# A change to a kernel

A Trainium2 kernel in Tile for eight cores. Each change is traced through the code before it is run; then its result is given, and at the end why.

## The inputs

From the reference program:

~~~python
kernel_name = 'mk_conv_preact_d2_conv_nhwc64_f3f681'
_drawn_inputs = setup_float32
def setup_float32(seed: int = 0):
    np.random.seed(seed)
    _w = jnp.asarray
    def _rec_inputs():
        import jax
        import jax.numpy as jnp
        _gk = jax.random.key(0)
        x = -0.000125 + 0.9999 * jax.random.normal(jax.random.fold_in(_gk, 1), (8, 256, 256, 64), jnp.float32)
        return x
    x = _rec_inputs()
    def _L0_conv_setup():
        import jax, jax.numpy as jnp
        import numpy as np
        N, R, C_IN, C_OUT, MODES = (8, 256, 64, 64, 16)
        key = jax.random.key(0)
        k1, k2, k3, k4, k5 = jax.random.split(key, 5)
        std = 1.0 / (C_IN * C_OUT) * np.sqrt(2.0)
        return {'X': jax.random.normal(k1, (N, R, R, C_IN), dtype=jnp.float32), 'W_res': jax.random.normal(k2, (C_IN, C_OUT), dtype=jnp.float32) / np.sqrt(C_IN), 'b_res': jax.random.normal(k3, (C_OUT,), dtype=jnp.float32) * 0.01, 'fw0': jax.random.normal(k4, (C_IN, C_OUT, MODES, MODES, 2), dtype=jnp.float32) * std, 'fw1': jax.random.normal(k5, (C_IN, C_OUT, MODES, MODES, 2), dtype=jnp.float32) * std}
    _L0_conv_all = _L0_conv_setup()
    _L0_conv_in = {k: v for k, v in _L0_conv_all.items() if k in ('W_res', 'b_res', 'fw0', 'fw1', )}
    del _L0_conv_all
    def _L1_conv_setup():
        import jax, jax.numpy as jnp
        import numpy as np
        M0F, M0B, M1 = (16, 16, 17)
        key = jax.random.key(0)
        k1, k2, k3 = jax.random.split(key, 3)
        X = jax.random.normal(k1, (16, 128, 128, 64), dtype=jnp.float32)
        kernel_re = jax.random.uniform(k2, (32, 17, 64, 64), dtype=jnp.float32)
        kernel_im = jax.random.uniform(k3, (32, 17, 64, 64), dtype=jnp.float32)
        return {'X': X, 'kernel_re': kernel_re, 'kernel_im': kernel_im}
    _L1_conv_all = _L1_conv_setup()
    _L1_conv_in = {k: v for k, v in _L1_conv_all.items() if k in ('kernel_re', 'kernel_im', )}
    del _L1_conv_all
    return {
        "x": x,
        "L0_conv_W_res": _L0_conv_in["W_res"],
        "L0_conv_b_res": _L0_conv_in["b_res"],
        "L0_conv_fw0": _L0_conv_in["fw0"],
        "L0_conv_fw1": _L0_conv_in["fw1"],
        "L1_conv_kernel_re": _L1_conv_in["kernel_re"],
        "L1_conv_kernel_im": _L1_conv_in["kernel_im"],
    }
def setup_float32(seed=0):
    import zlib
    import numpy as np
    out = dict(_drawn_inputs(seed))
    spreads = {}
    factors = {'L0_conv_b_res': 8.0, 'L0_conv_fw0': 64.0, 'L0_conv_fw1': 64.0}
    for name, (base, spread) in spreads.items():
        noise = np.random.default_rng([zlib.crc32(name.encode()), seed]).standard_normal(out[name].shape)
        drawn = base * np.exp(spread * noise) if base else spread * noise
        out[name] = jnp.asarray(drawn.astype(out[name].dtype))
    for name, factor in factors.items():
        out[name] = (out[name] * factor).astype(out[name].dtype)
    return out
def setup_inputs():
    return {k: jnp.asarray(v).astype(jnp.bfloat16) for k, v in setup_float32(0).items()}
~~~

## The kernel

This version passes the check below.

~~~python
import numpy as np
import ml_dtypes
from concourse import mybir, bass
from concourse.libnrt import PhysicalAddress, get_dma_mask_from_physical, logical_to_physical_core_id
G8 = [list(range(8))]
BF = mybir.dt.bfloat16
F32 = mybir.dt.float32
I32 = mybir.dt.int32
NLAND = 3
ALU = mybir.AluOpType
ACT = mybir.ActivationFunctionType
TH = 2.0 * np.pi / 256.0
NK = 17
POS = [ky // 2 if ky % 2 == 0 else 9 + ky // 2 for ky in range(NK)]
N_TOT = 65536.0
def input_shard_spec():
    e = ("core_a", "core_b", "hbm")
    return {
        "x": ("core_a", ("core_b", "hbm"), None, None),
        "L0_conv_fw0": (None, None, e, None, None),
        "L0_conv_fw1": (None, None, e, None, None),
        "L1_conv_kernel_re": (e, None, None, None),
        "L1_conv_kernel_im": (e, None, None, None),
    }
def _consts():
    p = np.arange(128)
    wp = np.arange(128)
    ky = np.arange(NK)
    g = np.zeros((128, 2, 3, NK))
    for wh in range(2):
        ph = TH * np.outer(wh * 128 + wp, ky)
        g[:, wh, 0] = np.sin(ph)
        g[:, wh, 1] = np.cos(ph)
        g[:, wh, 2] = -np.sin(ph)
    g2 = np.zeros((128, 128))
    for k in range(NK):
        al = (1.0 if k == 0 else 2.0) / N_TOT
        g2[2 * POS[k]] = al * np.cos(TH * k * wp)
        g2[2 * POS[k] + 1] = -al * np.sin(TH * k * wp)
    eye = np.eye(64)
    z = np.zeros((64, 64))
    mI = np.eye(128)
    mT = np.block([[z, -eye], [eye, z]])
    mD = np.block([[eye, z], [z, -eye]])
    mS = np.block([[z, eye], [eye, z]])
    sh = np.concatenate([g.reshape(128, -1), g2, mI, mT.T, mD.T, mS.T], axis=1)
    cores = []
    fcores = []
    for r in range(8):
        q, grp = r % 4, r // 4
        h = p // 2
        wh = p % 2
        H = 64 * q + h
        f1 = np.zeros((128, 2, NK, 2))
        for k in range(NK):
            for w_ in range(2):
                m = (wh == w_)
                f1[m, w_, k, 0] = np.cos(TH * k * H[m])
                f1[m, w_, k, 1] = np.sin(TH * k * H[m])
        inv = []
        for layer in range(2):
            I1 = np.zeros((128, 128))
            for par in range(2):
                sg = np.where((wh == 1) & (par == 1), -1.0, 1.0)
                for d in range(8):
                    for s in range(4):
                        if layer == 0:
                            kx = [2 * d, 2 * d + 1, 2 * d - 16, 2 * d - 15][s]
                        else:
                            e = 4 * d + s
                            kx = e if e < 16 else e - 32
                        row = par * 64 + (d * 4 + s) * 2
                        I1[row] = sg * np.cos(TH * kx * H)
                        I1[row + 1] = -sg * np.sin(TH * kx * H)
            inv.append(I1)
        a1 = (mI.T, mT.T) if r < 4 else (mD.T, mS.T)
        cores.append(np.concatenate([f1.reshape(128, -1), inv[0], inv[1], a1[0], a1[1]], axis=1))
        f = np.zeros((128, 8))
        f[:, grp] = 1.0
        if r == 0:
            f[:64, 2:4] = -N_TOT
            f[64:, 4:6] = -N_TOT
            f[:, 6] = N_TOT
        fcores.append(f)
    pm = ((p[:, None] % 64) // 2 == (p[None, :] % 64) // 2) / 131072.0
    sgn = np.where(p % 2 == 1, -1.0, 1.0).reshape(128, 1)
    fsh = np.concatenate([pm, np.eye(128), sgn], axis=1)
    bf = ml_dtypes.bfloat16
    return (sh.astype(bf), np.concatenate(cores, 0).astype(bf),
            fsh.astype(np.float32), np.concatenate(fcores, 0).astype(np.float32))
def kernel(tc, ins, outs):
    nc = tc.nc
    x, out = ins["x"], outs[0]
    c_sh, c_co, c_fs, c_fc = _consts()
    d_sh = nc.inline_tensor(c_sh, name="c_sh")
    d_co = nc.inline_tensor(c_co, name="c_co")
    d_fs = nc.inline_tensor(c_fs, name="c_fs")
    d_fc = nc.inline_tensor(c_fc, name="c_fc")
    from contextlib import ExitStack
    with ExitStack() as es:
        sb = es.enter_context(tc.sbuf_pool(name="sb", bufs=1))
        xp = es.enter_context(tc.sbuf_pool(name="xp", bufs=3))
        X = [None] * 4
        sh = sb.tile([128, c_sh.shape[1]], BF, name="sh")
        co = sb.tile([128, c_co.shape[1]], BF, name="co")
        fs = sb.tile([128, c_fs.shape[1]], F32, name="fs")
        fc = sb.tile([128, c_fc.shape[1]], F32, name="fc")
        Gm = sh[:, 0:102].rearrange("p (a f) -> p a f", a=2)
        G2 = sh[0:34, 102:230]
        cI, cT, cD, cS = [sh[:, 230 + 128 * i:230 + 128 * (i + 1)] for i in range(4)]
        F1 = co[:, 0:68]
        I1 = [co[:, 68 + 128 * i:68 + 128 * (i + 1)] for i in range(2)]
        L1m = [co[:, 324 + 128 * i:324 + 128 * (i + 1)] for i in range(2)]
        Pm = fs[:, 0:128]
        idf = fs[:, 128:256]
        sgn = fs[0:34, 256:257]
        gmask = fc[:, 0:2]
        dcm = fc[:, 2:6].rearrange("p (t s) -> p t s", t=2)
        ident = cI
        zz = sb.tile([128, 512], BF, name="zz")
        nc.vector.memset(zz[:], 0.0)
        nc.scalar.dma_start(out=sh[:], in_=d_sh[:, :])
        X[0] = xp.tile([128, 128, 64], BF, name="X", tag="X")
        x0src = x[0].rearrange("h (a w) c -> (h a) w c", a=2)
        for i in range(4):
            nc.sync.dma_start(out=X[0][:, 32 * i:32 * i + 32, :], in_=x0src[:, 32 * i:32 * i + 32, :])
        pid_a = nc.scalar.partition_id()
        pid = nc.sync.partition_id()
        nc.scalar.dma_start(out=co[:], in_=d_co[bass.ds(pid_a * 128, 128), :])
        nc.scalar.dma_start(out=fs[:], in_=d_fs[:, :])
        nc.scalar.dma_start(out=fc[:], in_=d_fc[bass.ds(pid_a * 128, 128), :])
        Wp0 = sb.tile([128, 2, NK, 2, 64], BF, name="Wp0")
        KT = sb.tile([128, 2, NK, 2, 64], BF, name="KT")
        Wb = sb.tile([65, 128], BF, name="Wb")
        Wd = sb.tile([128, 2, 64], BF, name="Wd")
        dcr = sb.tile([65, 8], BF, name="dcr")
        Zr = sb.tile([34, 2, 8, 4, 2, 64], BF, name="Zr")
        wk = es.enter_context(tc.sbuf_pool(name="wk", bufs=1))
        wk2 = es.enter_context(tc.sbuf_pool(name="wk2", bufs=2))
        sm = es.enter_context(tc.psum_pool(name="sm", bufs=6))
        gpp = es.enter_context(tc.psum_pool(name="gpp", bufs=1))
        dmp = gpp.tile([128, 512], F32, name="dmp", tag="dmp")
        es.enter_context(tc.manual_schedule())
        NOSYNC = mybir.DependencyInfo(mybir.DependencyClass.Sync, mybir.DependencyReason.DATA)
        gate = {}
        def xload(u, dep=None, parts=range(4)):
            src = x[u].rearrange("h (a w) c -> (h a) w c", a=2)
            for i in parts:
                d = nc.sync.dma_start(out=X[u][:, 32 * i:32 * i + 32, :], in_=src[:, 32 * i:32 * i + 32, :])
                if dep is not None:
                    tc.add_manual_dep(d.ins, dep.ins.name, NOSYNC, reason="gate")
        def evac(i, o, a):
            if i % 2:
                nc.vector.tensor_copy(o, a)
            else:
                nc.scalar.copy(o, a)
        def fl(ap):
            return ap.rearrange("p a b -> p (a b)")
        wsb_es = ExitStack()
        wsb = wsb_es.enter_context(tc.sbuf_pool(name="wsb", bufs=1))
        wt = {}
        def wload():
            nc.sync.dma_start(out=Wb[0:64, 0:64], in_=ins["L0_conv_W_res"][:, :])
            nc.sync.dma_start(out=Wb[64:65, 0:64], in_=ins["L0_conv_b_res"].rearrange("(a c) -> a c", a=1))
            nc.sync.dma_start(out=Wd[0:64, 0, :], in_=ins["L0_conv_W_res"][:, :])
            nc.sync.dma_start(out=Wd[64:128, 1, :], in_=ins["L0_conv_W_res"][:, :])
            for a in range(2):
                Nt = wsb.tile([128, 4100], BF, name="Nt%d" % a)
                wt[a] = Nt
                src = ins["L0_conv_fw%d" % a].rearrange("i o j k r -> i (o j k r)")
                nc.sync.dma_start(out=Nt[0:64, 1:4097], in_=src)
                nc.sync.dma_start(out=Nt[64:128, 0:4096], in_=src)
            Kn = wsb.tile([128, 2 * NK, 2, 64], BF, name="Kn")
            wt["K"] = Kn
            for ri, nm in enumerate(("re", "im")):
                kv = ins["L1_conv_kernel_" + nm].rearrange("(a b) y i j -> b i a y j", a=2)
                for b in range(2):
                    for a in range(2):
                        nc.sync.dma_start(out=Kn[64 * b:64 * b + 64, a * NK:(a + 1) * NK, ri, :], in_=kv[b, :, a])
        def wrepack():
            nc.vector.memset(Wp0[:, :, 16], 0.0)
            nc.vector.memset(dcr[:], 0.0)
            nc.vector.tensor_copy(dcr[64:65, 0:2], fc[64:65, 6:7].to_broadcast([1, 2]))
            for a in range(2):
                v = wt[a][:, 1:4097].rearrange("p (o j k r) -> p o j k r", o=64, j=2, k=16)[:, :, :, :, 0]
                for j in range(2):
                    (nc.vector.tensor_copy if a else nc.scalar.copy)(Wp0[:, a, 0:16, j, :].rearrange("p k o -> p o k"), v[:, :, j, :])
        def wprep():
            yield ("wait", 20.0)
            KTv = KT[:].rearrange("p a k b i -> p (a k) (b i)")
            for n0 in range(0, 34, 8):
                nn = min(8, 34 - n0)
                pt = sm.tile([128, 8, 128], BF, name="pt", tag="sm")
                for n in range(nn):
                    nc.tensor.transpose(pt[:, n, :], wt["K"][:, n0 + n, :, :].rearrange("p r j -> p (r j)"), ident)
                evac(n0 // 8, KTv[:, n0:n0 + nn, :], pt[:, 0:nn, :])
                yield ("pe", 0.6)
            wsb_es.close()
            gate["land"] = es.enter_context(tc.sbuf_pool(name="lp", bufs=NLAND))
        def gram(u, gp, t):
            for j in range(8):
                i = 8 * t + j
                ch = fl(X[u][:, 2 * i:2 * i + 2, :])
                nc.tensor.matmul(gp[:], ch, ch, start=(i == 0), stop=(i == 63))
        def xtr(u, xT, t):
            pt = sm.tile([128, 8, 128], BF, name="xtp", tag="sm")
            for j in range(8):
                i = 8 * t + j
                nc.tensor.transpose(pt[:, j, :], fl(X[u][:, 2 * i:2 * i + 2, :]), ident)
            evac(t, xT[:, 8 * t:8 * t + 8, :], pt[:])
        def fwd(u, layer, gp):
            Xu = X[u]
            yield ("acq", "A")
            A = wk2.tile([128, 68, 64], BF, name="A", tag="A")
            st = wk2.tile([128, 2], F32, name="st", tag="st")
            for i, c0 in enumerate(range(0, 64, 7)):
                n = min(7, 64 - c0)
                ps = sm.tile([128, 7, 68], F32, name="fps", tag="sm")
                for o_ in range(n):
                    nc.tensor.matmul(ps[:, o_, :], Xu[:, :, c0 + o_], F1, start=True, stop=True)
                evac(i, A[:, :, c0:c0 + n], ps[:, 0:n, :].rearrange("p c j -> p j c"))
                if c0 == 0:
                    gj = wk.tile([128, 128], F32, name="gj", tag="gj")
                    nc.vector.scalar_tensor_tensor(gj[:], gp[:], 1.0, idf, ALU.mult, ALU.mult, accum_out=st[:, 1:2])
                yield ("pe", 0.068 * n)
            yield ("rel", "G")
            yield ("wait", 0.7)
            S1 = wk2.tile([128, 8, 104], F32, name="S1", tag="S1")
            S1v = S1[:, :, 0:102].bitcast(BF).rearrange("p d (j f) -> p d j f", j=4)
            for t in range(2):
                pp = sm.tile([128, 9, 51], F32, name="pp", tag="sm")
                for k in range(9):
                    for wh in range(2):
                        j = wh * 34 + 2 * (8 * t + k)
                        nc.tensor.matmul(pp[:, k, :], fl(A[:, j:j + 2, :]), Gm[:, wh, :], start=(wh == 0), stop=(wh == 1))
                cp = nc.scalar.copy if t else nc.vector.tensor_copy
                if t == 0:
                    nc.vector.tensor_copy(st[:, 0:1], pp[:, 0, 17:18])
                    nc.vector.tensor_copy(S1[:, :, 102:104], st[:].unsqueeze(1).to_broadcast([128, 8, 2]))
                if layer == 0:
                    d0, e0 = (4 * t, 4 - 4 * t)
                    cp(S1v[:, d0:d0 + 4, 0:2, :].rearrange("p d j f -> p d (j f)"), pp[:, 0:8, :].rearrange("p (d j) f -> p d (j f)", j=2))
                    cp(S1v[:, e0:e0 + 4, 2:4, :], pp[:, 8:0:-1, :].rearrange("p (d j) f -> p d j f", j=2))
                else:
                    d0, e0 = (2 * t, 6 - 2 * t)
                    cp(S1v[:, d0:d0 + 2, :, :].rearrange("p d j f -> p d (j f)"), pp[:, 0:8, :].rearrange("p (d j) f -> p d (j f)", j=4))
                    cp(S1v[:, e0:e0 + 2, :, :], pp[:, 8:0:-1, :].rearrange("p (d j) f -> p d j f", j=4))
                yield ("pe", 0.6)
            yield ("rel", "A")
            yield ("acq", "R")
            R = wk2.tile([128, 8, 104], F32, name="R", tag="R")
            with tc.collective(replica_groups=G8, shared_outs=[R[:]], sems=1) as cc:
                (recv,) = cc.sems
                inc = cc.remote_dma_broadcast_einops(R[:], S1[:], remote_sem=recv, rearrange="R p S f -> S p R f")
                w = cc.wait_inc(recv, inc, acquire=[R[:]])
            gate[("R", u, layer)] = (R, w)
        def rsqrt(y, v):
            bits = wk.tile([128, 2], I32, name="bits", tag="bits")
            t = wk.tile([128, 2], F32, name="nt", tag="nt")
            hv = wk.tile([128, 2], F32, name="hv", tag="hv")
            nc.vector.tensor_scalar(bits[:], v[:].bitcast(I32), 1, None, ALU.logical_shift_right)
            nc.vector.tensor_scalar(y[:].bitcast(I32), bits[:], -1, 0x5F3759DF, ALU.mult, ALU.add)
            nc.vector.tensor_scalar(hv[:], v[:], -0.5, None, ALU.mult)
            for _ in range(2):
                nc.vector.tensor_tensor(t[:], y[:], y[:], ALU.mult)
                nc.vector.tensor_tensor(t[:], t[:], hv[:], ALU.mult)
                nc.vector.scalar_tensor_tensor(y[:], t[:], 1.5, y[:], ALU.add, ALU.mult)
        def mix(u, layer):
            R, _ = gate[("R", u, layer)]
            stp = sm.tile([128, 8, 2], F32, name="stp", tag="sm")
            nc.tensor.matmul(stp[:], Pm, R[:, :, 102:104], start=True, stop=True)
            ms = wk.tile([128, 2, 2], F32, name="ms", tag="ms")
            v = wk.tile([128, 2], F32, name="v", tag="v")
            r_ = wk.tile([128, 2], F32, name="r_", tag="r_")
            ng = wk.tile([128, 2, 2], F32, name="ng", tag="ng")
            nc.vector.tensor_reduce(ms[:], stp[:].rearrange("p (s r) f -> p s f r", s=2), mybir.AxisListType.X, ALU.add)
            nc.vector.tensor_tensor(v[:], ms[:, :, 0], ms[:, :, 0], ALU.mult)
            nc.vector.tensor_tensor(v[:], ms[:, :, 1], v[:], ALU.subtract)
            nc.vector.tensor_scalar(v[:], v[:], 0.0, 1e-5, ALU.max, ALU.add)
            rsqrt(r_, v)
            nc.vector.tensor_tensor(ng[:], dcm, ms[:, :, 0].unsqueeze(1).to_broadcast([128, 2, 2]), ALU.mult)
            up = sm.tile([128, 2, 4, 34], F32, name="up", tag="sm")
            Rv = R[:, :, 0:102].bitcast(BF).rearrange("p (s r) (j f) -> p s r j f", s=2, j=4)
            if layer == 0:
                grp = [(slice(0, 2), cI, cT), (slice(2, 4), cD, cS)]
            else:
                grp = [(slice(0, 4), L1m[0], L1m[1])]
            for sl, m1, m2 in grp:
                n = 0
                for m, f0 in ((m1, 17), (m2, 0)):
                    for r in range(4):
                        nc.tensor.matmul(up[:, :, sl, :], m, Rv[:, :, r, sl, f0:f0 + 34], start=(n == 0), stop=(n == 7))
                        n += 1
            yield ("pe", 1.2)
            yield ("rel", "R")
            Ub = wk2.tile([128, 2, NK, 2, 2, 2], BF, name="Ub", tag="Ub")
            for s in range(2):
                for a in range(2):
                    o = Ub[:, a, :, :, :, s].rearrange("p k b t -> p b t k")
                    i_ = up[:, s, 2 * a:2 * a + 2, :].rearrange("p b (t k) -> p b t k", t=2)
                    if a:
                        nc.vector.tensor_scalar(o, i_, r_[:, s:s + 1], None, ALU.mult)
                    else:
                        nc.scalar.activation(o, i_, ACT.Copy, scale=r_[:, s:s + 1])
            dcv = wk.tile([128, 2, 2], F32, name="dcv", tag="dcv")
            udc = up[:, :, 0, :].rearrange("p s (t k) -> p t s k", t=2)[:, :, :, 0]
            rb = r_[:].unsqueeze(1).to_broadcast([128, 2, 2])
            nc.vector.tensor_tensor(dcv[:], udc, ng[:], ALU.add)
            nc.vector.tensor_tensor(Ub[:, 0, 0, 0, :, :], dcv[:], rb, ALU.mult)
            W2 = None
            if layer == 0:
                nc.vector.tensor_tensor(dcr[0:64, 0:4].rearrange("p (t s) -> p t s", t=2), ng[0:64], r_[0:64].unsqueeze(1).to_broadcast([64, 2, 2]), ALU.mult)
                ro = wk.tile([128, 2], F32, name="ro", tag="ro")
                ro1 = wk.tile([128, 1], F32, name="ro1", tag="ro1")
                nc.vector.scalar_tensor_tensor(ro[:], r_[:], 1.0, gmask, ALU.mult, ALU.mult, accum_out=ro1[:])
                W2 = wk2.tile([128, 2, 64], BF, name="W2", tag="W2")
                nc.vector.tensor_scalar(W2[:], Wd[:], ro1[:], None, ALU.mult)
                gate[("W2", u)] = W2
            yield ("wait", 1.5)
            zp = sm.tile([128, 2, NK, 2, 2, 2], F32, name="zp", tag="sm")
            for a, ky in [(a, ky) for a in (0, 1) for ky in range(NK) if a + ky > 0] + [(0, 0)]:
                if True:
                    wl = (KT if layer else Wp0)[:, a, ky, :, :].rearrange("p b o -> p (b o)")
                    dc = layer == 0 and a == 0 and ky == 0
                    rhs = Ub[:, a, ky, :, :, :].rearrange("p b t s -> p (b t s)")
                    zo = zp[:, a, POS[ky], :, :, :].rearrange("p b t s -> p (b t s)")
                    nc.tensor.matmul(zo, wl, rhs, start=True, stop=not dc)
                    if dc:
                        nc.tensor.matmul(zo, Wb[:], dcr[:], start=False, stop=True)
            yield ("pe", 1.2)
            Z = wk2.tile([128, 2, 2, 2, NK, 2], BF, name="Zs", tag="Zs")
            for b in range(2):
                pr = slice(64 * b, 64 * b + 64)
                zi = zp[pr, :, :, b, :, :].rearrange("p a k t s -> p s (a k) t")
                zo = Z[pr].rearrange("p s v a k t -> p s v (a k) t")
                for s in range(2):
                    evac(b, zo[:, s, 0, :, :], zi[:, s, :, :])
                evac(b, zo[:, :, 1, :, 0], zi[:, :, :, 1])
                evac(b, zo[:, :, 1, :, 1], zi[:, :, :, 0])
            yield ("wait", 1.0)
            zt = sm.tile([34, 2, 2, 2, 128], BF, name="zt", tag="sm")
            for s in range(2):
                for a in range(2):
                    for v_ in range(2):
                        nc.tensor.transpose(zt[:, v_, s, a, :], Z[:, s, v_, a, :, :].rearrange("p k t -> p (k t)"), ident)
            yield ("pe", 0.5)
            S2 = wk.tile([34, 2, 4, 4, 2, 64], BF, name="S2", tag="S2")
            zti = zt[:].rearrange("p v s a (b c) -> p v (s a b) c", b=2)
            nc.scalar.copy(S2[:, :, 0, :, 0, :], zti[:, 0])
            nc.vector.tensor_scalar(S2[:, :, 0, :, 1, :], zti[:, 1], sgn, None, ALU.mult)
            S2v = S2[:].rearrange("p s q j r c -> p s q (j r c)")
            for q_ in range(1, 4):
                for s_ in range(2):
                    (nc.scalar.copy if (q_, s_) in ((1, 0), (3, 1)) else nc.vector.tensor_copy)(S2v[:, s_, q_, :], S2v[:, s_, 0, :])
            S2v = S2v.rearrange("p s q f -> p (s q) f")
            yield ("acq", "Z")
            with tc.collective(replica_groups=G8, shared_outs=[Zr[:]], sems=1) as cc:
                (recv,) = cc.sems
                inc = 0
                for par, (p0, p1) in enumerate(((0, 18), (18, 34))):
                    inc += cc.remote_dma_broadcast_einops(
                        Zr[p0:p1, par].rearrange("p r j i c -> p r (j i c)"), S2v[p0:p1],
                        remote_sem=recv, rearrange="R p S f -> S p R f")
                gate[("Z", u, layer)] = cc.wait_inc(recv, inc, acquire=[Zr[:]])
            yield ("wait", 5.5)
        def inverse(u):
            yield ("acq", "B")
            B = wk.tile([128, 64, 128], BF, name="B", tag="B")
            lw = Zr[:].rearrange("p a r j i c -> p (a r j i) c")
            for t in range(16):
                ps = sm.tile([128, 4, 128], F32, name="ips", tag="sm")
                for j in range(4):
                    nc.tensor.matmul(ps[:, j, :], lw[:, :, 4 * t + j], G2, start=True, stop=True)
                evac(t, B[:, 4 * t:4 * t + 4, :], ps[:])
                yield ("pe", 0.3)
            yield ("rel", "Z")
            yield ("wait", 0.5)
            gate["B"] = B
        def unit(u):
            if u > 0:
                yield ("acq", "X")
                X[u] = xp.tile([128, 128, 64], BF, name="X", tag="X")
                if u == 1:
                    xload(u, None, range(2))
                key = ("R", 0, 0) if u == 1 else (("Z", 0, 0) if u == 2 else ("Z", 1, 0))
                while key not in gate:
                    yield ("poll", 0.5)
                dep = gate[key]
                xload(u, dep[1] if u == 1 else dep, range(2, 4) if u == 1 else range(4))
                yield ("wait", 6.0 if u == 1 else 10.0)
            else:
                yield ("wait", 3.4)
            yield ("acq", "G")
            gp = gpp.tile([128, 128], F32, name="gp", tag="gp")
            for t in range(8):
                gram(u, gp, t)
                yield ("pe", 0.6)
            yield from fwd(u, 0, gp)
            if u == 0:
                wrepack()
            t_e1 = now[0]
            yield ("acq", "T")
            xT = wk.tile([128, 64, 128], BF, name="xT", tag="xT")
            for t in range(8):
                xtr(u, xT, t)
                yield ("pe", 0.55)
            if now[0] < t_e1 + 4.5:
                yield ("wait", t_e1 + 4.5 - now[0])
            yield from mix(u, 0)
            yield from inverse(u)
            yield ("acq", "G")
            B = gate["B"]
            gp = gpp.tile([128, 128], F32, name="gp", tag="gp")
            W2 = fl(gate[("W2", u)][:])
            for c in range(16):
                ps = sm.tile([128, 512], F32, name="mps", tag="sm")
                nc.tensor.matmul(ps[:], I1[0], B[:, :, 8 * c:8 * c + 8].rearrange("p c w -> p w c"), start=True, stop=False)
                for j in range(4):
                    nc.tensor.matmul(ps[:, 128 * j:128 * j + 128], xT[:, 4 * c + j, :], W2, start=False, stop=(j == 3))
                tmp = wk2.tile([128, 512], BF, name="tmp", tag="tmp", bufs=4)
                nc.scalar.activation(tmp[:], ps[:], ACT.Silu)
                xs = fl(X[u][:, 8 * c:8 * c + 8, :])
                nc.vector.tensor_tensor(xs, xs, tmp[:], ALU.add)
                yield ("pe", 0.55)
                if c >= 5 and c % 2 == 1:
                    gram(u, gp, c // 2 - 2)
                    yield ("pe", 0.55)
            yield ("rel", "B")
            yield ("rel", "T")
            for t in (6, 7):
                gram(u, gp, t)
                yield ("pe", 0.6)
            yield from fwd(u, 1, gp)
            yield ("wait", 4.5)
            yield from mix(u, 1)
            yield from inverse(u)
            B = gate["B"]
            for c in range(16):
                xs = fl(X[u][:, 8 * c:8 * c + 8, :])
                ps = sm.tile([128, 512], F32, name="mps", tag="sm")
                pe_add = c % 2 == 1
                nc.tensor.matmul(ps[:], I1[1], B[:, :, 8 * c:8 * c + 8].rearrange("p c w -> p w c"), start=True, stop=not pe_add)
                if pe_add:
                    nc.tensor.matmul(ps[:], ident, xs, start=False, stop=True)
                    nc.scalar.copy(xs, ps[:])
                else:
                    nc.vector.tensor_tensor(xs, xs, ps[:], ALU.add)
                done[u] += 1
                yield ("pe", 0.4)
            yield ("rel", "B")
        done = [0] * 4
        def gather():
            for u in range(4):
                for ch in range(8):
                    while done[u] < 2 * ch + 2:
                        yield ("poll", 0.5)
                    gather_chunk(u, ch)
                    yield ("wait", 5.8)
                yield ("rel", "X")
        def gather_chunk(u, ch):
            lands = [gate["land"].tile([128, 7, 512], BF, name="land%d" % i, tag="land%d" % i) for i in range(2)]
            srcs = [fl(X[u][:, 16 * ch + 8 * i:16 * ch + 8 * i + 8, :]) for i in range(2)]
            with tc.collective(replica_groups=G8, shared_outs=[l[:] for l in lands], sems=2, stream="g", alternate_barrier_sems=True) as cc:
                for arm in tc.SwitchCoreId([mybir.EngineType.Pool], n=128):
                    rank = arm.logical % 8
                    base = arm.logical - rank
                    phys = lambda r: logical_to_physical_core_id(base + r, arm.node_id_4, trn_type="TRN2")
                    root = phys(0)
                    if rank == 0:
                        cc.wait_entry_barrier(synchronizes=[l[:] for l in lands])
                        tot = sum(bin(get_dma_mask_from_physical(phys(r), root)).count("1") for r in range(1, 8))
                        for i in range(2):
                            cc.wait_inc(cc.sems[i], tot, acquire=[lands[i][:]])
                    else:
                        pa = PhysicalAddress.from_phys(root, node_id=arm.node_id_4)
                        for i in range(2):
                            cc.remote_dma(lands[i][:, rank - 1, :], srcs[i], remote_sem=cc.sems[i], pid=pa.pnc, routing_id=pa.rid,
                                          dma_engine_mask=get_dma_mask_from_physical(arm.pa.phys, root))
            with tc.If(pid == 0):
                for i in range(2):
                    c0 = 1024 * ch + 512 * i
                    o0 = out[u].rearrange("(q h) (a w) c -> (h a) q (w c)", q=4, a=2)[:, :, c0:c0 + 512]
                    o1 = out[4 + u].rearrange("(q h) (a w) c -> (h a) q (w c)", q=4, a=2)[:, :, c0:c0 + 512]
                    nc.sync.dma_start(out=o0[:, 0, :], in_=srcs[i])
                    nc.sync.dma_start(out=o0[:, 1:4, :], in_=lands[i][:, 0:3, :])
                    nc.sync.dma_start(out=o1, in_=lands[i][:, 3:7, :])
        nc.gpsimd.memset(Zr[:], 0.0)
        nc.gpsimd.memset(Wb[:], 0.0)
        nc.gpsimd.memset(Wd[:], 0.0)
        wload()
        free = {"A": 2, "R": 2, "Z": 1, "B": 1, "T": 1, "G": 1, "X": 2}
        streams = [[gather(), 0.0, None], [unit(0), 0.0, None], [wprep(), 0.0, None]] + [[unit(u), 0.0, None] for u in (1, 2, 3)]
        t = 0.0
        now = [0.0]
        while streams:
            now[0] = t
            pick = None
            for s in streams:
                if s[2] is not None:
                    if free[s[2]] == 0:
                        continue
                if s[1] <= t + 1e-9:
                    pick = s
                    break
            if pick is None:
                nxt = min(s[1] for s in streams if (s[2] is None or free[s[2]] > 0))
                while t < min(nxt, 85.0) - 0.15:
                    nc.tensor.matmul(dmp[:], zz[:, 0:128], zz[:, 0:512], start=True, stop=True)
                    t += 0.25
                t = max(t, nxt)
                continue
            if pick[2] is not None:
                free[pick[2]] -= 1
                pick[2] = None
            try:
                k, a = next(pick[0])
            except StopIteration:
                streams.remove(pick)
                continue
            if k == "pe":
                t += a
            elif k in ("wait", "poll"):
                pick[1] = t + a
            elif k == "acq":
                pick[2] = a
            elif k == "rel":
                free[a] += 1
~~~

## The check

Each version is built for the chip and then run in the instruction-level simulator with its race detector on. The run must end, and the outputs must be finite and agree with the reference within bounds. A version can fail by a data race, a semaphore race, a deadlock, NaN or inf, wrong values, a read of memory that it has not written, or a refusal by the build. The simulator fills memory that was never written with NaN and refuses most reads of bytes that still belong to an earlier tile. Tile gives a tile its slot at its first write; tiles of one tag take their slots in the order in which the code first writes them, while other ready work may be reordered; a deadlock over slots is found when the kernel is built.

## Change 1, to the kernel above

~~~diff
--- before.py
+++ after.py
@@ -6,7 +6,7 @@
 BF = mybir.dt.bfloat16
 F32 = mybir.dt.float32
 I32 = mybir.dt.int32
-NLAND = 3
+NLAND = 6
 ALU = mybir.AluOpType
 ACT = mybir.ActivationFunctionType
 TH = 2.0 * np.pi / 256.0
@@ -137,9 +137,9 @@
         Zr = sb.tile([34, 2, 8, 4, 2, 64], BF, name="Zr")
         wk = es.enter_context(tc.sbuf_pool(name="wk", bufs=1))
         wk2 = es.enter_context(tc.sbuf_pool(name="wk2", bufs=2))
+        wk3 = es.enter_context(tc.sbuf_pool(name="wk3", bufs=3))
         sm = es.enter_context(tc.psum_pool(name="sm", bufs=6))
-        gpp = es.enter_context(tc.psum_pool(name="gpp", bufs=1))
-        dmp = gpp.tile([128, 512], F32, name="dmp", tag="dmp")
+        gpp = es.enter_context(tc.psum_pool(name="gpp", bufs=2))
         es.enter_context(tc.manual_schedule())
         NOSYNC = mybir.DependencyInfo(mybir.DependencyClass.Sync, mybir.DependencyReason.DATA)
         gate = {}
@@ -170,13 +170,15 @@
                 src = ins["L0_conv_fw%d" % a].rearrange("i o j k r -> i (o j k r)")
                 nc.sync.dma_start(out=Nt[0:64, 1:4097], in_=src)
                 nc.sync.dma_start(out=Nt[64:128, 0:4096], in_=src)
+        def kload(dep):
             Kn = wsb.tile([128, 2 * NK, 2, 64], BF, name="Kn")
             wt["K"] = Kn
             for ri, nm in enumerate(("re", "im")):
                 kv = ins["L1_conv_kernel_" + nm].rearrange("(a b) y i j -> b i a y j", a=2)
                 for b in range(2):
                     for a in range(2):
-                        nc.sync.dma_start(out=Kn[64 * b:64 * b + 64, a * NK:(a + 1) * NK, ri, :], in_=kv[b, :, a])
+                        d = nc.sync.dma_start(out=Kn[64 * b:64 * b + 64, a * NK:(a + 1) * NK, ri, :], in_=kv[b, :, a])
+                        tc.add_manual_dep(d.ins, dep.ins.name, NOSYNC, reason="gate")
         def wrepack():
             nc.vector.memset(Wp0[:, :, 16], 0.0)
             nc.vector.memset(dcr[:], 0.0)
@@ -186,9 +188,13 @@
                 for j in range(2):
                     (nc.vector.tensor_copy if a else nc.scalar.copy)(Wp0[:, a, 0:16, j, :].rearrange("p k o -> p o k"), v[:, :, j, :])
         def wprep():
-            yield ("wait", 20.0)
+            while "K" not in wt:
+                yield ("poll", 0.5)
+            yield ("wait", 14.0)
             KTv = KT[:].rearrange("p a k b i -> p (a k) (b i)")
             for n0 in range(0, 34, 8):
+                yield ("acq", "V")
+                yield ("rel", "V")
                 nn = min(8, 34 - n0)
                 pt = sm.tile([128, 8, 128], BF, name="pt", tag="sm")
                 for n in range(nn):
@@ -197,6 +203,10 @@
                 yield ("pe", 0.6)
             wsb_es.close()
             gate["land"] = es.enter_context(tc.sbuf_pool(name="lp", bufs=NLAND))
+        def need(u):
+            if u:
+                yield ("acq", "V")
+                yield ("rel", "V")
         def gram(u, gp, t):
             for j in range(8):
                 i = 8 * t + j
@@ -215,6 +225,7 @@
             st = wk2.tile([128, 2], F32, name="st", tag="st")
             for i, c0 in enumerate(range(0, 64, 7)):
                 n = min(7, 64 - c0)
+                yield from need(u)
                 ps = sm.tile([128, 7, 68], F32, name="fps", tag="sm")
                 for o_ in range(n):
                     nc.tensor.matmul(ps[:, o_, :], Xu[:, :, c0 + o_], F1, start=True, stop=True)
@@ -255,28 +266,30 @@
                 w = cc.wait_inc(recv, inc, acquire=[R[:]])
             gate[("R", u, layer)] = (R, w)
         def rsqrt(y, v):
-            bits = wk.tile([128, 2], I32, name="bits", tag="bits")
-            t = wk.tile([128, 2], F32, name="nt", tag="nt")
-            hv = wk.tile([128, 2], F32, name="hv", tag="hv")
-            nc.vector.tensor_scalar(bits[:], v[:].bitcast(I32), 1, None, ALU.logical_shift_right)
+            bits = wk3.tile([128, 2], I32, name="bits", tag="bits")
+            t = wk3.tile([128, 2], F32, name="nt", tag="nt")
+            hv = wk3.tile([128, 2], F32, name="hv", tag="hv")
+            nc.vector.tensor_scalar(bits[:], v[:].bitcast(I32), 0x7FFFFFFF, 1, ALU.bitwise_and, ALU.logical_shift_right)
             nc.vector.tensor_scalar(y[:].bitcast(I32), bits[:], -1, 0x5F3759DF, ALU.mult, ALU.add)
-            nc.vector.tensor_scalar(hv[:], v[:], -0.5, None, ALU.mult)
+            nc.vector.tensor_scalar(hv[:], v[:], 0.5, None, ALU.mult)
             for _ in range(2):
                 nc.vector.tensor_tensor(t[:], y[:], y[:], ALU.mult)
                 nc.vector.tensor_tensor(t[:], t[:], hv[:], ALU.mult)
                 nc.vector.scalar_tensor_tensor(y[:], t[:], 1.5, y[:], ALU.add, ALU.mult)
         def mix(u, layer):
+            if u == 0:
+                yield ("acq", "V")
             R, _ = gate[("R", u, layer)]
             stp = sm.tile([128, 8, 2], F32, name="stp", tag="sm")
             nc.tensor.matmul(stp[:], Pm, R[:, :, 102:104], start=True, stop=True)
-            ms = wk.tile([128, 2, 2], F32, name="ms", tag="ms")
-            v = wk.tile([128, 2], F32, name="v", tag="v")
-            r_ = wk.tile([128, 2], F32, name="r_", tag="r_")
-            ng = wk.tile([128, 2, 2], F32, name="ng", tag="ng")
+            ms = wk3.tile([128, 2, 2], F32, name="ms", tag="ms")
+            v = wk3.tile([128, 2], F32, name="v", tag="v")
+            r_ = wk3.tile([128, 2], F32, name="r_", tag="r_")
+            ng = wk3.tile([128, 2, 2], F32, name="ng", tag="ng")
             nc.vector.tensor_reduce(ms[:], stp[:].rearrange("p (s r) f -> p s f r", s=2), mybir.AxisListType.X, ALU.add)
-            nc.vector.tensor_tensor(v[:], ms[:, :, 0], ms[:, :, 0], ALU.mult)
-            nc.vector.tensor_tensor(v[:], ms[:, :, 1], v[:], ALU.subtract)
-            nc.vector.tensor_scalar(v[:], v[:], 0.0, 1e-5, ALU.max, ALU.add)
+            for s_ in range(2):
+                nc.vector.scalar_tensor_tensor(v[:, s_:s_ + 1], ms[:, s_, 0:1], ms[:, s_, 0:1], ms[:, s_, 1:2], ALU.mult, ALU.subtract)
+            nc.vector.tensor_scalar(v[:], v[:], 0.0, 1e-5, ALU.min, ALU.subtract)
             rsqrt(r_, v)
             nc.vector.tensor_tensor(ng[:], dcm, ms[:, :, 0].unsqueeze(1).to_broadcast([128, 2, 2]), ALU.mult)
             up = sm.tile([128, 2, 4, 34], F32, name="up", tag="sm")
@@ -302,7 +315,7 @@
                         nc.vector.tensor_scalar(o, i_, r_[:, s:s + 1], None, ALU.mult)
                     else:
                         nc.scalar.activation(o, i_, ACT.Copy, scale=r_[:, s:s + 1])
-            dcv = wk.tile([128, 2, 2], F32, name="dcv", tag="dcv")
+            dcv = wk3.tile([128, 2, 2], F32, name="dcv", tag="dcv")
             udc = up[:, :, 0, :].rearrange("p s (t k) -> p t s k", t=2)[:, :, :, 0]
             rb = r_[:].unsqueeze(1).to_broadcast([128, 2, 2])
             nc.vector.tensor_tensor(dcv[:], udc, ng[:], ALU.add)
@@ -310,8 +323,8 @@
             W2 = None
             if layer == 0:
                 nc.vector.tensor_tensor(dcr[0:64, 0:4].rearrange("p (t s) -> p t s", t=2), ng[0:64], r_[0:64].unsqueeze(1).to_broadcast([64, 2, 2]), ALU.mult)
-                ro = wk.tile([128, 2], F32, name="ro", tag="ro")
-                ro1 = wk.tile([128, 1], F32, name="ro1", tag="ro1")
+                ro = wk3.tile([128, 2], F32, name="ro", tag="ro")
+                ro1 = wk3.tile([128, 1], F32, name="ro1", tag="ro1")
                 nc.vector.scalar_tensor_tensor(ro[:], r_[:], 1.0, gmask, ALU.mult, ALU.mult, accum_out=ro1[:])
                 W2 = wk2.tile([128, 2, 64], BF, name="W2", tag="W2")
                 nc.vector.tensor_scalar(W2[:], Wd[:], ro1[:], None, ALU.mult)
@@ -344,6 +357,7 @@
                     for v_ in range(2):
                         nc.tensor.transpose(zt[:, v_, s, a, :], Z[:, s, v_, a, :, :].rearrange("p k t -> p (k t)"), ident)
             yield ("pe", 0.5)
+            yield ("acq", "Z")
             S2 = wk.tile([34, 2, 4, 4, 2, 64], BF, name="S2", tag="S2")
             zti = zt[:].rearrange("p v s a (b c) -> p v (s a b) c", b=2)
             nc.scalar.copy(S2[:, :, 0, :, 0, :], zti[:, 0])
@@ -353,7 +367,6 @@
                 for s_ in range(2):
                     (nc.scalar.copy if (q_, s_) in ((1, 0), (3, 1)) else nc.vector.tensor_copy)(S2v[:, s_, q_, :], S2v[:, s_, 0, :])
             S2v = S2v.rearrange("p s q f -> p (s q) f")
-            yield ("acq", "Z")
             with tc.collective(replica_groups=G8, shared_outs=[Zr[:]], sems=1) as cc:
                 (recv,) = cc.sems
                 inc = 0
@@ -362,12 +375,15 @@
                         Zr[p0:p1, par].rearrange("p r j i c -> p r (j i c)"), S2v[p0:p1],
                         remote_sem=recv, rearrange="R p S f -> S p R f")
                 gate[("Z", u, layer)] = cc.wait_inc(recv, inc, acquire=[Zr[:]])
+            if u == 0:
+                yield ("rel", "V")
             yield ("wait", 5.5)
         def inverse(u):
             yield ("acq", "B")
             B = wk.tile([128, 64, 128], BF, name="B", tag="B")
             lw = Zr[:].rearrange("p a r j i c -> p (a r j i) c")
             for t in range(16):
+                yield from need(u)
                 ps = sm.tile([128, 4, 128], F32, name="ips", tag="sm")
                 for j in range(4):
                     nc.tensor.matmul(ps[:, j, :], lw[:, :, 4 * t + j], G2, start=True, stop=True)
@@ -380,14 +396,14 @@
             if u > 0:
                 yield ("acq", "X")
                 X[u] = xp.tile([128, 128, 64], BF, name="X", tag="X")
-                if u == 1:
-                    xload(u, None, range(2))
                 key = ("R", 0, 0) if u == 1 else (("Z", 0, 0) if u == 2 else ("Z", 1, 0))
                 while key not in gate:
                     yield ("poll", 0.5)
                 dep = gate[key]
-                xload(u, dep[1] if u == 1 else dep, range(2, 4) if u == 1 else range(4))
-                yield ("wait", 6.0 if u == 1 else 10.0)
+                xload(u, dep[1] if u == 1 else dep)
+                if u == 1:
+                    kload(dep[1])
+                yield ("wait", 7.5 if u == 1 else 10.0)
             else:
                 yield ("wait", 3.4)
             yield ("acq", "G")
@@ -402,6 +418,7 @@
             yield ("acq", "T")
             xT = wk.tile([128, 64, 128], BF, name="xT", tag="xT")
             for t in range(8):
+                yield from need(u)
                 xtr(u, xT, t)
                 yield ("pe", 0.55)
             if now[0] < t_e1 + 4.5:
@@ -413,6 +430,7 @@
             gp = gpp.tile([128, 128], F32, name="gp", tag="gp")
             W2 = fl(gate[("W2", u)][:])
             for c in range(16):
+                yield from need(u)
                 ps = sm.tile([128, 512], F32, name="mps", tag="sm")
                 nc.tensor.matmul(ps[:], I1[0], B[:, :, 8 * c:8 * c + 8].rearrange("p c w -> p w c"), start=True, stop=False)
                 for j in range(4):
@@ -451,44 +469,42 @@
         done = [0] * 4
         def gather():
             for u in range(4):
-                for ch in range(8):
-                    while done[u] < 2 * ch + 2:
-                        yield ("poll", 0.5)
+                for ch in range(16):
+                    while done[u] < ch + 1:
+                        yield ("poll", 0.3)
                     gather_chunk(u, ch)
-                    yield ("wait", 5.8)
+                    yield ("wait", 2.8)
                 yield ("rel", "X")
         def gather_chunk(u, ch):
-            lands = [gate["land"].tile([128, 7, 512], BF, name="land%d" % i, tag="land%d" % i) for i in range(2)]
-            srcs = [fl(X[u][:, 16 * ch + 8 * i:16 * ch + 8 * i + 8, :]) for i in range(2)]
-            with tc.collective(replica_groups=G8, shared_outs=[l[:] for l in lands], sems=2, stream="g", alternate_barrier_sems=True) as cc:
+            land = gate["land"].tile([128, 7, 512], BF, name="land", tag="land")
+            src = fl(X[u][:, 8 * ch:8 * ch + 8, :])
+            with tc.collective(replica_groups=G8, shared_outs=[land[:]], sems=1, stream="g%d" % (ch % 2), alternate_barrier_sems=True) as cc:
+                (recv,) = cc.sems
                 for arm in tc.SwitchCoreId([mybir.EngineType.Pool], n=128):
                     rank = arm.logical % 8
                     base = arm.logical - rank
                     phys = lambda r: logical_to_physical_core_id(base + r, arm.node_id_4, trn_type="TRN2")
                     root = phys(0)
                     if rank == 0:
-                        cc.wait_entry_barrier(synchronizes=[l[:] for l in lands])
+                        cc.wait_entry_barrier(synchronizes=[land[:]])
                         tot = sum(bin(get_dma_mask_from_physical(phys(r), root)).count("1") for r in range(1, 8))
-                        for i in range(2):
-                            cc.wait_inc(cc.sems[i], tot, acquire=[lands[i][:]])
+                        cc.wait_inc(recv, tot, acquire=[land[:]])
                     else:
                         pa = PhysicalAddress.from_phys(root, node_id=arm.node_id_4)
-                        for i in range(2):
-                            cc.remote_dma(lands[i][:, rank - 1, :], srcs[i], remote_sem=cc.sems[i], pid=pa.pnc, routing_id=pa.rid,
-                                          dma_engine_mask=get_dma_mask_from_physical(arm.pa.phys, root))
+                        cc.remote_dma(land[:, rank - 1, :], src, remote_sem=recv, pid=pa.pnc, routing_id=pa.rid,
+                                      dma_engine_mask=get_dma_mask_from_physical(arm.pa.phys, root))
+            c0 = 512 * ch
+            o0 = out[u].rearrange("(q h) (a w) c -> (h a) q (w c)", q=4, a=2)[:, :, c0:c0 + 512]
+            o1 = out[4 + u].rearrange("(q h) (a w) c -> (h a) q (w c)", q=4, a=2)[:, :, c0:c0 + 512]
             with tc.If(pid == 0):
-                for i in range(2):
-                    c0 = 1024 * ch + 512 * i
-                    o0 = out[u].rearrange("(q h) (a w) c -> (h a) q (w c)", q=4, a=2)[:, :, c0:c0 + 512]
-                    o1 = out[4 + u].rearrange("(q h) (a w) c -> (h a) q (w c)", q=4, a=2)[:, :, c0:c0 + 512]
-                    nc.sync.dma_start(out=o0[:, 0, :], in_=srcs[i])
-                    nc.sync.dma_start(out=o0[:, 1:4, :], in_=lands[i][:, 0:3, :])
-                    nc.sync.dma_start(out=o1, in_=lands[i][:, 3:7, :])
+                nc.sync.dma_start(out=o0[:, 0, :], in_=src)
+                nc.sync.dma_start(out=o0[:, 1:4, :], in_=land[:, 0:3, :])
+                nc.sync.dma_start(out=o1, in_=land[:, 3:7, :])
         nc.gpsimd.memset(Zr[:], 0.0)
         nc.gpsimd.memset(Wb[:], 0.0)
         nc.gpsimd.memset(Wd[:], 0.0)
         wload()
-        free = {"A": 2, "R": 2, "Z": 1, "B": 1, "T": 1, "G": 1, "X": 2}
+        free = {"A": 2, "R": 2, "Z": 1, "B": 1, "T": 1, "G": 2, "X": 2, "V": 1}
         streams = [[gather(), 0.0, None], [unit(0), 0.0, None], [wprep(), 0.0, None]] + [[unit(u), 0.0, None] for u in (1, 2, 3)]
         t = 0.0
         now = [0.0]
@@ -504,6 +520,8 @@
                     break
             if pick is None:
                 nxt = min(s[1] for s in streams if (s[2] is None or free[s[2]] > 0))
+                if t < min(nxt, 85.0) - 0.15:
+                    dmp = sm.tile([128, 512], F32, name="dmp", tag="sm")
                 while t < min(nxt, 85.0) - 0.15:
                     nc.tensor.matmul(dmp[:], zz[:, 0:128], zz[:, 0:512], start=True, stop=True)
                     t += 0.25
~~~

### Trace

1. Hunks in order.
- `NLAND` 3 to 6: pool `lp`, now one tag `land` instead of two.
- New SBUF pool `wk3` (bufs 3). `gpp` goes to bufs 2 and tile `dmp` leaves it.
- `kload(dep)` split from `wload`: tile `Kn`, eight sync DMAs with a manual dep.
- `wprep`: polls `"K"`, waits 14.0, takes and returns token `V`. `need(u)` is new, used in `fwd`, `inverse`, the transposes and the layer 0 output loop.
- `rsqrt` and the variance: sign of `v` turned, mask added, tags moved to `wk3`.
- `mix`: unit 0 holds `V` from start to the Z collective; `acq Z` moves before S2.
- `unit`: unit 1 loads all of X behind the R wait.
- Gather: 16 chunks, one land tile, streams `g0`/`g1`, one semaphore.
- `free`: G 2, V 1. `dmp` becomes a tile of tag `sm`.

2. PSUM banks. Before: `sm` 6, `dmp` 1, `gp` 1, so 8. Now `sm` 6 and `gp` 2, so 8 of the 8 banks. `dmp` is [128,512] F32, 2048 bytes, one bank. It is written by matmuls only and never read, so its slot frees after its last matmul.

3. SBUF, in bytes per partition, padded to 32.
- sb: sh 1504, co 1184, fs 1056, fc 32, zz 1024, Wp0 8704, KT 8704, Wb 256, Wd 256, dcr 32, Zr 16384: 39136.
- xp: 3 × 16384 = 49152; running 88288.
- wk: xT 16384, B 16384, S2 8192, gj 512 = 41472; running 129760.
- wk2: (8704+32+3328+3328+544+256+544) × 2 = 33472, plus tmp 4096; running 167328.
- wk3: ten tags × 32 × 3 = 960; running 168288.
- lp: 7168 × 6 = 43008, the same as 2 × 3 × 7168. Total 211296.
The Trainium skill (SBUF) gives about 208 KiB usable. It fits with about 1,500 to spare. While `wsb` stands it takes 25152, less than `lp`.

4. The arithmetic. `scalar_tensor_tensor(v, ms0, ms0, ms1, mult, subtract)` is mean² − E[x²] = −var. Then `0.0, 1e-5, ALU.min, ALU.subtract` gives −(var+1e-5). `rsqrt` masks with `0x7FFFFFFF`, shifts by 1: the magnitude's bits halved. `hv = 0.5*v` is −0.5|v|, the same value as the old −0.5·v. The Newton step `(t + 1.5)*y` is unchanged. Both operations of the new instruction are bit operations, so no arithmetic op is mixed in. Would the mask be rounded to fp32? The Trainium skill (DVE scalar operands) says an immediate in raw-bit mode is a raw 32-bit pattern; how the builder encodes it is not printed. The pointer scalar `ms[:, s_, 0:1]` and both tensor inputs start at partition 0, so no quadrant mismatch arises.

5. Who writes `Kn` before `wprep` reads it, and is KT complete before `mix(0, 1)`? Run the host loop. Unit 0: start 3.4, gram to 8.2, column matmuls to 12.55, wait to 13.25, two row steps to 14.45; `gate[("R",0,0)]` is set, and `wrepack` follows without a yield. Transposes run to 18.85, and unit 0 has priority all that time, so unit 1 sees the gate at 18.85 and calls `kload` then. The `wt[a]` tiles were read earlier. `wprep` polled just before at 18.85, sees `"K"` at about 20.15, and sleeps to 34.15.
Unit 0 `mix(0,0)`: 18.95 takes V; 20.15, 21.65, 22.85, 23.85, 24.35 takes Z, issues the collective, releases V; wakes about 29.95. `inverse` to 34.75, then wait 0.5: `wprep` chunk one, to 35.35. Output loop 22 × 0.55 to 47.45, gram to 48.65, column step to 53.0, wait 0.7: two chunks, to 54.2. Row steps to 55.4, wait 4.5: the last two chunks, to 56.6. `mix(0,1)` starts at 59.9. All five KT pieces are emitted before it, and `wsb_es.close()` and `gate["land"]` come before any `done[0]`.

6. Can V and Z lock each other? Unit 0 holds V while it asks for Z; `inverse(u)` for another unit holds Z while `need` asks for V. If unit 1 had Z before `mix(0,1)` asked, the host loop would poll for ever. Where is unit 1 then? It wakes at 26.35, runs six gram steps to 29.95, and gets no room until 56.6. Two gram steps to 57.8, then about five of ten column chunks to 60.18. At that point unit 0 takes V, and `yield from need(u)` stops unit 1 inside `fwd`, long before its transposes and Z. Unit 2 and unit 3 are behind it, and T (1) stands in the way too. Unit 0 takes Z, emits the collective and runs `rel V`. It calls `mix` no more after that, so V stays free. The cycle cannot close in this emission order.

7. Token V in the other streams: `acq` followed by `rel` is consumed in one pick, since `next` returns `rel` at once. No leak.

8. G = 2 with `gp` bufs 2. The tile's last read is the `gj` instruction in the first trip of `fwd`, emitted before `rel G`. Unit 1 and unit 0 hold one each at 35.35; no third owner is emitted. The slots match the token.

9. Tag `sm` with a longer-lived `zt`: `acq Z` now sits between the transposes and the S2 copies, so a blocked unit keeps one bank. With four units, one may be in that state per unit outside the Z holder, at most three; `up`, `zp` and `zt` are not held together by one unit. Three banks remain for the loops, whose tiles are evacuated before their yield. Z is freed by `inverse`, which needs one bank at a time, so the block is finite. S2 (bufs 1) is now written and sent after Z is owned, with no yield in between.

10. `wk3` tiles `r_`, `ng` live over yields. T allows one layer 0 mix; layer 1 mixes of earlier units add at most two near it. Three slots cover that in the emission seen.

11. Gather. `done[u] < ch + 1`: for ch 0 the slice is columns 0 to 7, written by c = 0; ch 15 is 120 to 127, written by c = 15. `c0 = 512*ch` ends at 7680+512 = 8192. Land rows 0:3 are ranks 1 to 3, rows 3:7 ranks 4 to 7, as `rank - 1` writes. The total `tot` counts seven senders on the one `recv`; land is acquired by that wait before the sync reads. Could chunk 2's increments meet chunk 0's wait, both on `g0`? The root runs `wait_entry_barrier(synchronizes=[land[:]])` and barrier semaphores alternate per stream; the body of `tc.collective` is not printed, so semaphore reuse beyond that is not decidable here.

12. Unit 1's load: `dep[1]` is the wait instruction, and all sync DMAs of `wload` were issued earlier, so nothing on that queue that R needs lies behind it.

13. Weighing. No step ends in a fault. The nearest were the V/Z cycle, closed by the order in step 6, and the space total, with about 1,500 bytes left. The riskiest new access is the root's read of `land` under two streams, closed by `cc.wait_inc(recv, tot, acquire=[land[:]])`. The remaining doubt lies in stream semaphores and in the mask immediate. The forecast is a pass.

Verdict before the run: it passes the check (chance of passing: 75 in 100).

### Result

The version passed the check.

## Why change 1 passed

A near version deadlocked:

~~~text
concourse.bass_interp.DeadlockException: Deadlock detected!
Tile r__5008 (needed by I-5018, InstTensorScalarPtr from kernel.py::272) is waiting for a slot of tag 'r_' (without tag= or offset=, a tile's tag is its name) of pool 'wk' (bufs=1); all of that tag's slots are held by r__4968.
If the tiles on a line above must be live at the same time, raise bufs= for their tag or give some of them another tag.
Core 0, ins I-5019, InstTensorScalarPtr from kernel.py::273 deadlocked waiting for instruction I-5018, InstTensorScalarPtr from kernel.py::272 to start in instruction I-5019
[cut]
~~~

From that version to this one (the hunks that bear on the fault; 3 others are left out):

~~~diff
--- before.py
+++ after.py
@@ -138,4 +138,5 @@
         wk = es.enter_context(tc.sbuf_pool(name="wk", bufs=1))
         wk2 = es.enter_context(tc.sbuf_pool(name="wk2", bufs=2))
+        wk3 = es.enter_context(tc.sbuf_pool(name="wk3", bufs=3))
         sm = es.enter_context(tc.psum_pool(name="sm", bufs=6))
         gpp = es.enter_context(tc.psum_pool(name="gpp", bufs=2))
@@ -282,8 +283,8 @@
             stp = sm.tile([128, 8, 2], F32, name="stp", tag="sm")
             nc.tensor.matmul(stp[:], Pm, R[:, :, 102:104], start=True, stop=True)
-            ms = wk.tile([128, 2, 2], F32, name="ms", tag="ms")
-            v = wk.tile([128, 2], F32, name="v", tag="v")
-            r_ = wk.tile([128, 2], F32, name="r_", tag="r_")
-            ng = wk.tile([128, 2, 2], F32, name="ng", tag="ng")
+            ms = wk3.tile([128, 2, 2], F32, name="ms", tag="ms")
+            v = wk3.tile([128, 2], F32, name="v", tag="v")
+            r_ = wk3.tile([128, 2], F32, name="r_", tag="r_")
+            ng = wk3.tile([128, 2, 2], F32, name="ng", tag="ng")
             nc.vector.tensor_reduce(ms[:], stp[:].rearrange("p (s r) f -> p s f r", s=2), mybir.AxisListType.X, ALU.add)
             for s_ in range(2):
@@ -357,4 +358,5 @@
                         nc.tensor.transpose(zt[:, v_, s, a, :], Z[:, s, v_, a, :, :].rearrange("p k t -> p (k t)"), ident)
             yield ("pe", 0.5)
+            yield ("acq", "Z")
             S2 = wk.tile([34, 2, 4, 4, 2, 64], BF, name="S2", tag="S2")
             zti = zt[:].rearrange("p v s a (b c) -> p v (s a b) c", b=2)
@@ -366,5 +368,4 @@
                     (nc.scalar.copy if (q_, s_) in ((1, 0), (3, 1)) else nc.vector.tensor_copy)(S2v[:, s_, q_, :], S2v[:, s_, 0, :])
             S2v = S2v.rearrange("p s q f -> p (s q) f")
-            yield ("acq", "Z")
             with tc.collective(replica_groups=G8, shared_outs=[Zr[:]], sems=1) as cc:
                 (recv,) = cc.sems
~~~

Easiest to break were `r_` and `ng`. `mix` writes both before `yield ("pe", 1.2)` and reads both after `yield ("rel", "R")`. At the first yield, where `t` advances, a unit earlier in the `streams` list can become ready, be picked and start its own `mix`.

The code is emitted under `tc.manual_schedule()`. With one slot, the second `r_` is then written on the vector queue ahead of the first one's last vector reads, and the slot cannot free.

The near version shows this: `r__5008` waits for tag `r_` of `wk` (bufs=1), held by `r__4968`. The needing I-5018 is the `y[:].bitcast(I32)` write in `rsqrt`. Which two units met is not printed; a layer 1 mix cutting into a later unit's layer 0 mix is likely.

The rule comes from the message: a first write waits for a slot. `wk3` with `bufs=3` gives three slots. Token X (2), with unit 0 taking none, leaves at most three units live, so three suffice.

The moved `("acq", "Z")` closes a like gap for S2, which stays in `wk`: from its first write to its collective no yield remains. That S2 would have deadlocked next is likely, not run.

The starting kernel also kept `r_` in `wk` with this yield; no token there forbids the overlap, so likely its emission times kept mixes apart.

The trace in hindsight. The forecast was right. Step 10 decided it: it names `r_` and `ng` as live over yields and counts three owners. It does not state the danger, a later mix's write emitted ahead of the earlier mix's reads, and it leaves token X out of the bound. Step 9 closes S2 with "no yield in between", which the code confirms. Step 13 ranks the V/Z cycle and the space total as nearest and omits the slot risk.

Recounted: 211296 bytes with about 1,500 spare, `mix(0,1)` starting at 59.9 or just after, five KT pieces by 56.6.

Step 11 rested on the unprinted body of `tc.collective`, step 4 on an unprinted encoding; the pass settles both for the check, not for a chip.

To carry over. When a change lets hand-interleaved generators overlap under a manual schedule, list each tile written before a yield and read after it, and check that its tag has a slot for every generator that can stand there at once.
